# A change to a kernel

A Trainium2 kernel in raw Bass. Each change is traced through the code before it is run; then its result is given, and at the end why.

## The inputs

From the reference program:

~~~python
kernel_name = 'mk_adaln_attn_ffn_d2_seqx_r8_71c9fd'
~~~

The reference program's inputs, by name, type and shape:

~~~text
x: float32 [64, 32, 512]
itok_B_78_3631: int32 [64]
itok_B_0_4: int32 [64]
itok_B_6_15: int32 [64]
itok_B_0_7: int32 [64]
L0_cond_log_dt: float32 [32]
L0_cond_C: float32 [32, 64, 2]
L0_cond_log_A_real: float32 [32, 64]
L0_cond_A_imag: float32 [32, 64]
L0_cond_D: float32 [32]
L0_attn_wq: float32 [512, 6144]
L0_attn_wkv: float32 [512, 8256]
L0_attn_wo: float32 [4096, 512]
L0_cond2_weight: float32 [512, 512]
L0_cond2_bias: float32 [512]
L0_cond2_lora_A: float32 [5, 512, 32]
L0_cond2_lora_B: float32 [512, 32]
L0_ffn_w_gate: float32 [8, 170, 64]
L0_ffn_w_up: float32 [8, 170, 64]
L0_ffn_w_down: float32 [8, 64, 170]
L1_cond_base_weight: float32 [512, 512]
L1_cond_base_bias: float32 [512]
L1_cond_lora_A_w: float32 [32, 16, 512]
L1_cond_lora_B_w: float32 [32, 512, 16]
L1_attn_bv_q: float32 [4, 128]
L1_attn_bv_k: float32 [4, 128]
L1_attn_bv_v: float32 [4, 128]
L1_cond2_W: float32 [512, 512]
L1_cond2_Wr: float32 [8, 512]
L1_cond2_A: float32 [8, 16, 512]
L1_cond2_B: float32 [8, 512, 16]
L1_ffn_W_base: float32 [512, 512]
L1_ffn_b_base: float32 [512]
L1_ffn_W_router: float32 [8, 512]
L1_ffn_b_router: float32 [8]
L1_ffn_lora_A: float32 [8, 512, 16]
L1_ffn_lora_B: float32 [8, 16, 512]
~~~

## The kernel

This version passes the check below. Parts that the changes do not touch are left out, as marked.

~~~python
from contextlib import ExitStack
import numpy as np
import concourse.bass as bass
from concourse import mybir
F32 = mybir.dt.float32
F32R = mybir.dt.float32r
I32 = mybir.dt.int32
U32 = mybir.dt.uint32
ACT = mybir.ActivationFunctionType
ALU = mybir.AluOpType
AX_X = mybir.AxisListType.X
P = 128
BATCH, SEQ, DIM = 64, 32, 512
TOK = BATCH * SEQ
KC = DIM // P
TT = 512
NT = TOK // TT
SUBS = TT // P
BPT = TT // SEQ
HEADS, DH, DQ = 32, 128, 192
GH = 2
# ... lines 22 to 24 left out
QOFF, KOFF, VOFF, OOFF = 0, KC * GH * DH, 2 * KC * GH * DH, 3 * KC * GH * DH
NST = 64
LI, LJ = 16, 32
RROW = DIM + P
OCT, OH, OD = 8, 170, 64
HID = OCT * OH
HT = -(-HID // P)
LAB, LR = 5, 32
ADA, AR = 32, 16
NE, ER = 8, 16
# ... lines 35 to 38 left out
MAGIC = 12582912.0
LN2_HI, LN2_LO = 0.693359375, -2.12194440e-4
TWO_PI = (6.28125, 1.9350051879882812e-3, 3.019915978e-7)
PI_IN = 3.1415925
# ... lines 43 to 53 left out
def constant_table():
    p = np.arange(P)
    part = p // NST
    li = LJ * (LI - 1 - np.arange(LI))
    lj = LJ - 1 - np.arange(LJ)
    lags = np.concatenate([li, li, lj])
    quarter = np.zeros((P, 2 * LI + LJ))
    quarter[:, :LI] = (1 + part)[:, None]
    quarter[:, LI:2 * LI] = (2 + part)[:, None]
    quarter[:, 2 * LI:] = (1 - part)[:, None]
# ... lines 64 to 68 left out
    fields = {
        "lags": np.broadcast_to(lags, (P, len(lags))),
# ... lines 71 to 73 left out
        "causal_add": np.where(np.arange(SEQ)[None] <= q[:, None], 0.0, NEG),
# ... lines 75 to 79 left out
        "iota": np.broadcast_to(np.arange(NE), (P, NE)),
        "count": np.broadcast_to(1 + np.arange(NE), (P, NE)),
# ... lines 82 to 84 left out
    at, n = {}, 0
    for name, a in fields.items():
        at[name] = (n, n + a.shape[1])
        n += a.shape[1]
    return np.concatenate(list(fields.values()), 1).astype(np.float32), at
# ... lines 90 to 98 left out
def build_program(nc, t):
    _, CONST = constant_table()
    ctx = ExitStack()
    with ctx:
        def sb(stack, name, shape, dt=F32):
            return stack.enter_context(nc.sbuf_tensor(name, shape, dt))
        def sem(stack, name):
            return stack.enter_context(nc.semaphore(name))
        resid = sb(ctx, "resid", [P, KC, TOK])
        consts = sb(ctx, "consts", [P, t["consts"].shape[1]])
        psum = ctx.enter_context(nc.psum_tensor("psum", [P, 8, TT], F32))
        kernel_rows = nc.dram_tensor("kernel_rows", [SEQ, RROW], F32, kind="Internal").ap()
        def const(name):
            a, b = CONST[name]
            return consts[:, a:b]
        def mm3(pe, out, w, x, start, stop):
            pe.matmul(out, w[0], x[0], start=start, stop=False)
            pe.matmul(out, w[0], x[1], start=False, stop=False)
            return pe.matmul(out, w[1], x[0], start=False, stop=stop)
        attn = ctx.enter_context(ExitStack())
        y_hi = sb(attn, "y_hi", [P, KC, TOK], F32R)
        y_lo = sb(attn, "y_lo", [P, KC, TOK], F32R)
        wraw = sb(attn, "wraw", [P, GW])
        raw_loaded = [sem(attn, f"raw_loaded{i}") for i in range(NT)]
        s4d_and_convolution(nc, t, sb, sem, const, consts, resid, psum, kernel_rows, y_hi, y_lo, wraw, raw_loaded)
        attention(nc, t, sb, sem, const, mm3, resid, psum, y_hi, y_lo, wraw, raw_loaded)
        attn.close()
        octonion_ffn(nc, t, sb, sem, const, mm3, resid, psum)
        layer_one(nc, t, sb, sem, const, mm3, resid, psum)
# ... lines 128 to 141 stand in the diff
        theta = sb(ctx, "theta", [P, SEQ, NW])
        turns = sb(ctx, "turns", [P, SEQ, NW])
        mag = sb(ctx, "mag", [P, SEQ, LI + LJ])
        left = sb(ctx, "left", [P, SEQ, LI])
        right = sb(ctx, "right", [P, SEQ, LJ])
        skip = sb(ctx, "skip", [LI, SEQ * LJ])
        rows = sb(ctx, "rows", [LI, SEQ * LJ])
# ... lines 149 to 155 stand in the diff
        rows_ready, rows_stored = sem(ctx, "rows_ready"), sem(ctx, "rows_stored")
        hankel_in = [sem(ctx, f"hankel_in{i}") for i in range(NB)]
        hankel_free = sem(ctx, "hankel_free")
        mask_ready = sem(ctx, "mask_ready")
        conv_done, bank_free = sem(ctx, "conv_done"), sem(ctx, "bank_free")
        masked, y_hi_done, ymask_free = sem(ctx, "masked"), sem(ctx, "y_hi_done"), sem(ctx, "ymask_free")
        overlapping = bass.AP(tensor=kernel_rows.tensor, offset=0, ap=[[RROW, SEQ], [1, P], [1, DIM]])
        block = ctx.enter_context(nc.Block())
        @block.sync
        def _(sp):
            sp.dma_start(prm[:], t["s4d"]).then_inc(params_in, 16)
            sp.dma_start(consts[:], t["consts"]).then_inc(const_in, 16)
            sp.dma_start(skip[:], t["skip"]).then_inc(params_in, 16)
            sp.dma_start(lensi[:], t["lengths"]).then_inc(params_in, 16)
            sp.dma_start(kernel_rows[:, DIM:RROW], t["zeros"]).then_inc(rows_stored, 16)
            for c in range(KC):
                sp.dma_start(resid[:, c, :], t["xT"][c * P:(c + 1) * P, :]).then_inc(x_in, 16)
            for p in range(NT):
                sp.dma_start(wraw[:, p * PIECE:(p + 1) * PIECE],
                             t["attn_w"][0, :, p * PIECE:(p + 1) * PIECE]).then_inc(raw_loaded[p], 16)
            sp.wait_ge(rows_ready, 1)
# ... lines 177 to 287 stand in the diff
            then(dve.tensor_copy(lens[:], lensi[:]))
            for c in range(KC):
                ts(mask[:, c, :], lens[:], const("feature")[:, c:c + 1], None, ALU.is_gt)
# ... lines 291 to 367 stand in the diff
    NPJ, NTL = 6, 6
    ctx = ExitStack()
    with ctx:
        w_hi = [sb(ctx, f"w_hi{i}", [P, GW], F32R) for i in range(2)]
        w_lo = [sb(ctx, f"w_lo{i}", [P, GW], F32R) for i in range(2)]
        qT = sb(ctx, "qT", [P, GH, TT])
        kT = sb(ctx, "kT", [P, GH, TT])
        v_tok = sb(ctx, "v_tok", [P, SUBS, GH * DH])
        NBK = GH * SUBS
        sc = sb(ctx, "sc", [P, NBK, SEQ])
        ex = sb(ctx, "ex", [P, NBK, SEQ])
        stat = sb(ctx, "stat", [P, 3, NBK])
        probT = sb(ctx, "probT", [P, NBK, P])
        o_hi = sb(ctx, "o_hi", [P, GH, TT], F32R)
        o_lo = sb(ctx, "o_lo", [P, GH, TT], F32R)
        hi_split, lo_split = sem(ctx, "hi_split"), sem(ctx, "lo_split")
        cleared = sem(ctx, "cleared")
        proj_done, proj_free = sem(ctx, "proj_done"), sem(ctx, "proj_free")
        scores_done = sem(ctx, "scores_done")
        shifted, exp_done = sem(ctx, "shifted"), sem(ctx, "exp_done")
        prob_ready, soft_step = sem(ctx, "prob_ready"), sem(ctx, "soft_step")
        pv_done, out_done = sem(ctx, "pv_done"), sem(ctx, "out_done")
        o_hi_done, tail_free = sem(ctx, "o_hi_done"), sem(ctx, "tail_free")
        block = ctx.enter_context(nc.Block())
        def weight(par, off, n=P):
            return w_hi[par][:, off:off + n], w_lo[par][:, off:off + n]
        @block.sync
        def _(sp):
            with sp.Fori(1, GROUPS) as g:
                for p in range(NT):
                    sp.wait_ge(lo_split, g * NT + (p + 1 - NT))
                    sp.dma_start(wraw[:, p * PIECE:(p + 1) * PIECE],
                                 t["attn_w"][bass.ds(g, 1), :, p * PIECE:(p + 1) * PIECE]
                                 .rearrange("g p n -> (g p) n")).then_inc(raw_loaded[p], 16)
        def split_hi(act, group, par, p):
            act.wait_ge(raw_loaded[p], group * 16 + 16)
            act.activation(w_hi[par][:, p * PIECE:(p + 1) * PIECE], wraw[:, p * PIECE:(p + 1) * PIECE],
                           ACT.Copy).then_inc(hi_split, 1)
        @block.gpsimd
        def _(pool):
# ... lines 408 to 411 left out
            def split_lo(group, par, p):
                pool.wait_ge(hi_split, group * NT + (p + 1))
                cols = slice(p * PIECE, (p + 1) * PIECE)
                pool.tensor_tensor(w_lo[par][:, cols], wraw[:, cols], w_hi[par][:, cols].bitcast(F32),
                                   ALU.subtract).then_inc(lo_split, 1)
            for p in range(NT):
                split_lo(0, 0, p)
            with pool.Fori(0, TURNS - 1) as it:
                for j in range(STEPS):
                    split_lo(it * 2 + (j // NT + 1), (j // NT + 1) % 2, j % NT)
# ... lines 422 to 424 left out
        def _(act):
            def evac_proj(S, e, dst):
                bank = e % 3
                act.wait_ge(proj_done, S * NPJ + (e + 1))
                act.activation(dst, psum[:, bank, :], ACT.Copy).then_inc(proj_free, 1)
            def o_high(S, a):
                act.wait_ge(pv_done, S * GH + (a + 1))
                act.activation(o_hi[:, a, :], psum[:, 5 + a, :], ACT.Copy).then_inc(o_hi_done, 1)
            def steps(it, steps_of, last):
                for j in steps_of:
                    S = it * STEPS + j
# ... lines 436 to 440 left out
                    if not (last and j >= NT):
                        split_hi(act, it * 2 + (j // NT + 1), (j // NT + 1) % 2, j % NT)
# ... lines 443 to 449 left out
            act.sem_inc(proj_free, 3)
            act.wait_ge(cleared, 2)
            with act.Fori(0, TURNS - 1) as it:
                steps(it, range(STEPS), False)
# ... lines 454 to 457 left out
        def _(dve):
            NSOFT = 5
            def tail(S, tile):
                for a in range(GH):
                    dve.wait_ge(o_hi_done, S * GH + (a + 1))
                    dve.tensor_tensor(o_lo[:, a, :], psum[:, 5 + a, :], o_hi[:, a, :].bitcast(F32),
                                      ALU.subtract).then_inc(tail_free, 1)
                for m in range(KC):
                    bank = 5 + (GH + m) % 3
                    dve.wait_ge(out_done, S * KC + (m + 1))
                    part = resid[:, m, tile * TT:(tile + 1) * TT]
                    dve.tensor_tensor(part, psum[:, bank, :], part, ALU.add).then_inc(tail_free, 1)
            def softmax(S):
                n = [0]
                def then(ins):
                    n[0] += 1
                    ins.then_inc(soft_step, 1)
                    dve.wait_ge(soft_step, S * NSOFT + n[0])
                dve.wait_ge(scores_done, S + 1)
                blocks = psum[:, 3:5, :].rearrange("p a (s n) -> p (a s) n", n=P)
                for b in range(P // SEQ):
                    q = slice(b * SEQ, (b + 1) * SEQ)
                    ins = dve.scalar_tensor_tensor(
                        out=sc[q, :, :], in0=blocks[q, :, b * SEQ:(b + 1) * SEQ], scalar=SCALE0,
                        in1=const("causal_add")[q, :].unsqueeze(1).broadcast_to([SEQ, NBK, SEQ]),
                        op0=ALU.mult, op1=ALU.add)
                then(ins)
                top, total, inv = stat[:, 0, :], stat[:, 1, :], stat[:, 2, :]
                then(dve.tensor_reduce(top, sc[:], AX_X, ALU.max))
                dve.tensor_tensor(sc[:], sc[:], top.unsqueeze(2).broadcast_to([P, NBK, SEQ]),
                                  ALU.subtract).then_inc(shifted, 1)
                dve.wait_ge(exp_done, S + 1)
                then(dve.tensor_reduce(total, ex[:], AX_X, ALU.add))
                then(dve.reciprocal(inv, total))
                then(dve.tensor_tensor(ex[:], ex[:], inv.unsqueeze(2).broadcast_to([P, NBK, SEQ]), ALU.mult))
                for b in range(P // SEQ):
                    q = slice(b * SEQ, (b + 1) * SEQ)
                    ins = dve.transpose(probT[q, :, b * SEQ:(b + 1) * SEQ], ex[q, :, :])
                ins.then_inc(prob_ready, 1)
                assert n[0] == NSOFT
            dve.sem_inc(tail_free, 3)
            dve.wait_ge(cleared, 1)
            dve.sem_inc(prob_ready, 1)
            with dve.Fori(0, TURNS) as it:
                for j in range(STEPS):
                    tail(it * STEPS + j, (j - 1) % NT)
                    softmax(it * STEPS + j)
            tail(TURNS * STEPS, NT - 1)
        @block.tensor
        def _(pe):
# ... lines 508 to 510 left out
            def project(S, e, par, off, tile):
                bank = proj_bank(S, e)
                cols = slice(tile * TT, (tile + 1) * TT)
                for c in range(KC):
                    mm = mm3(pe, bank, weight(par, off + c * GH * DH), (y_hi[:, c, cols], y_lo[:, c, cols]),
                             c == 0, c == KC - 1)
                mm.then_inc(proj_done, 1)
            def values(S, e, par, tile, half):
                bank = proj_bank(S, e)
                for i in range(2):
                    at = tile * TT + (2 * half + i) * P
                    for c in range(KC):
                        out = bank[:, i * GH * DH:(i + 1) * GH * DH]
                        mm = mm3(pe, out, (y_hi[:, c, at:at + P], y_lo[:, c, at:at + P]),
                                 weight(par, VOFF + c * GH * DH, GH * DH), c == 0, c == KC - 1)
                mm.then_inc(proj_done, 1)
            def scores(S, a, e):
                pe.wait_ge(proj_free, S * NPJ + (3 + e + 1))
                for i in range(SUBS):
                    tok = slice(i * P, (i + 1) * P)
                    mm = pe.matmul(psum[:, 3 + a, tok], qT[:, a, tok], kT[:, a, tok], start=True, stop=True)
                if a == GH - 1:
                    mm.then_inc(scores_done, 1)
            def prob_times_v(S):
                for a in range(GH):
# ... lines 536 to 539 left out
                    for i in range(SUBS):
                        mm = pe.matmul(psum[:, 5 + a, i * P:(i + 1) * P], v_tok[:, i, a * DH:(a + 1) * DH],
                                       probT[:, a * SUBS + i, :], start=True, stop=True)
                    mm.then_inc(pv_done, 1)
            def output(S, par):
                pe.wait_ge(tail_free, S * NTL + (3 + GH))
                for m in range(KC):
                    pe.wait_ge(tail_free, S * NTL + (GH + m + 1))
                    for a in range(GH):
                        mm = mm3(pe, psum[:, 5 + (GH + m) % 3, :], weight(par, OOFF + a * DIM + m * P),
                                 (o_hi[:, a, :], o_lo[:, a, :]), a == 0, a == GH - 1)
                    mm.then_inc(out_done, 1)
            pe.wait_ge(cleared, 4)
            with pe.Fori(0, TURNS) as it:
                for j in range(STEPS):
                    S, par, tile = it * STEPS + j, j // NT, j % NT
                    if tile == 0:
                        pe.wait_ge(lo_split, it * (2 * NT) + (par + 1) * NT)
# ... lines 558 to 569 left out
def octonion_ffn(nc, t, sb, sem, const, mm3, resid, psum):
    ctx = ExitStack()
    with ctx:
        c2_hi, c2_lo = (sb(ctx, f"c2_{x}", [P, C2_COLS], F32R) for x in ("hi", "lo"))
# ... lines 574 to 576 left out
        label_i = sb(ctx, "label_i", [P, BATCH], I32)
        label_mask = sb(ctx, "label_mask", [P, 2, BATCH])
# ... lines 579 to 585 left out
        rank_done, masked, rank_hi_done, rank_ready = (sem(ctx, n) for n in ("rank_done", "masked", "rank_hi_done", "rank_ready"))
# ... lines 587 to 590 left out
        A_OFF, B_OFF = KC * DIM, KC * DIM + KC * 2 * P
# ... lines 592 to 600 left out
        with nc.Block() as block:
            @block.sync
            def _(sp):
                sp.dma_start(small[:, 0:4], t["c2_bias"]).then_inc(base_in, 16)
                sp.dma_start(base[:], t["oct_base"]).then_inc(base_in, 16)
                sp.dma_start(label_i[:], t["labels"]).then_inc(base_in, 16)
                sp.dma_start(c2_raw[:], t["c2_w"]).then_inc(weights_in, 16)
                for n, (w, c) in enumerate(TC):
                    if n >= 2:
                        sp.wait_ge(signed, n - 1)
                    sp.dma_start(raw[:, n % 2, :], t["oct_up"][w, c * P:(c + 1) * P, :]).then_inc(tern_in[n % 2], 16)
                for n, (a, b) in enumerate(TD, len(TC)):
                    sp.wait_ge(signed, n - 1)
                    sp.dma_start(raw[:, n % 2, 0:(b - a) * DIM].rearrange("p (a n) -> p a n", n=DIM),
# ... lines 615 to 617 left out
            def _(act):
                act.wait_ge(weights_in, 16)
                act.activation(c2_hi[:], c2_raw[:], ACT.Copy).then_inc(c2_hi_done, 1)
            @block.tensor
            def _(pe):
                pe.wait_ge(sums_ready, 1)
                pe.matmul(psum[:, 0, 0:3], const("ones"), small[:, 4:7],
                          start=True, stop=True).then_inc(sums_done, 1)
            @block.vector
            def _(dve):
                n = [0]
                def then(ins):
                    n[0] += 1
                    ins.then_inc(tern_step, 1)
                    dve.wait_ge(tern_step, n[0])
                dve.wait_ge(base_in, 48)
                then(dve.tensor_reduce(small[:, 4:7], base[:], AX_X, ALU.add, apply_absolute_value=True))
                dve.sem_inc(sums_ready, 1)
# ... lines 636 to 644 left out
                for k, (w, width) in enumerate([(w, HID) for w, _ in TC] + [(2, (b - a) * DIM) for a, b in TD]):
                    dve.wait_ge(tern_in[k % 2], 16 * (k // 2 + 1))
                    src = raw[:, k % 2, 0:width]
# ... lines 648 to 652 left out
                    dve.sem_inc(scale_ready, 1)
            @block.gpsimd
            def _(pool):
                pool.wait_ge(c2_hi_done, 1)
                pool.tensor_tensor(c2_lo[:], c2_raw[:], c2_hi[:].bitcast(F32), ALU.subtract).then_inc(c2_ready, 1)
# ... lines 658 to 677 left out
        with nc.Block() as block:
            @block.scalar
            def _(act):
                with act.Fori(0, NT) as tile:
                    for c in range(KC):
                        act.activation(x_hi[:, c, :], resid[:, c, bass.ds(tile * TT, TT)], ACT.Copy).then_inc(x_hi_done, 1)
                    for k in range(2):
                        act.wait_ge(masked, tile * 2 + (k + 1))
                        act.activation(rank_hi[:, k, :], rank[:, k, :], ACT.Copy).then_inc(rank_hi_done, 1)
# ... lines 687 to 689 left out
                    for h in range(HT):
# ... lines 691 to 695 left out
                        act.activation(h_hi[0:r, h % 2, :], hid[0:r, h % 2, :], ACT.Copy).then_inc(h_hi_done, 1)
            @block.vector
            def _(dve):
                dve.sem_inc(down_free, KC)
                with dve.Fori(0, NT) as tile:
                    for c in range(KC):
                        dve.wait_ge(x_hi_done, tile * KC + (c + 1))
                        dve.tensor_tensor(x_lo[:, c, :], resid[:, c, bass.ds(tile * TT, TT)],
                                          x_hi[:, c, :].bitcast(F32), ALU.subtract).then_inc(x_ready, 1)
                    for k in range(2):
                        dve.wait_ge(rank_done, tile * 2 + (k + 1))
                        own = label_mask[:, k, bass.ds(tile * BPT, BPT)].unsqueeze(2).broadcast_to([P, BPT, SEQ])
                        dve.tensor_tensor(rank[:, k, :].rearrange("p (b s) -> p b s", s=SEQ),
                                          psum[:, k, :].rearrange("p (b s) -> p b s", s=SEQ), own,
                                          ALU.mult).then_inc(masked, 1)
                        dve.wait_ge(rank_hi_done, tile * 2 + (k + 1))
                        dve.tensor_tensor(rank_lo[:, k, :], rank[:, k, :], rank_hi[:, k, :].bitcast(F32),
                                          ALU.subtract).then_inc(rank_ready, 1)
                    for m in range(KC):
                        dve.wait_ge(z_hi_done, tile * KC + (m + 1))
                        dve.scalar_tensor_tensor(out=z_lo[:, m, :], in0=psum[:, 4 + m, :], scalar=small[:, m:m + 1],
                                                 in1=z_hi[:, m, :].bitcast(F32), op0=ALU.add,
                                                 op1=ALU.subtract).then_inc(z_ready, 1)
                    for h in range(HT):
# ... lines 720 to 725 left out
                        dve.tensor_tensor(h_lo[0:r, h % 2, :], hid[0:r, h % 2, :], h_hi[0:r, h % 2, :].bitcast(F32),
                                          ALU.subtract).then_inc(h_ready, 1)
                    for m in range(KC):
                        dve.wait_ge(down_done, tile + 1)
                        part = resid[:, m, bass.ds(tile * TT, TT)]
                        dve.scalar_tensor_tensor(out=part, in0=psum[:, 4 + m, :], scalar=s_down, in1=part,
                                                 op0=ALU.mult, op1=ALU.add).then_inc(down_free, 1)
            @block.tensor
            def _(pe):
                with pe.Fori(0, NT) as tile:
                    for c in range(KC):
                        pe.wait_ge(x_ready, tile * KC + (c + 1))
                        x = x_hi[:, c, :], x_lo[:, c, :]
                        for k in range(2):
                            mm = mm3(pe, psum[:, k, :], c2(A_OFF + c * 2 * P + k * P), x, c == 0, c == KC - 1)
                            if c == KC - 1:
                                mm.then_inc(rank_done, 1)
# ... lines 743 to 748 left out
                    for k in range(2):
                        pe.wait_ge(rank_ready, tile * 2 + (k + 1))
                        for m in range(KC):
                            mm = mm3(pe, psum[:, 4 + m, :], c2(B_OFF + m * P), (rank_hi[:, k, :], rank_lo[:, k, :]),
# ... lines 753 to 755 left out
                    def gate_up(h):
                        r = min(P, HID - h * P)
                        for c in range(KC):
                            if h == 0:
                                pe.wait_ge(z_ready, tile * KC + (c + 1))
                            for w in range(2):
# ... lines 762 to 764 left out
                                mm = pe.matmul(out, wt, z_lo[:, c, :], start=False, stop=(c == KC - 1))
                        mm.then_inc(up_done, 1)
                    def down_product(h):
                        r = min(P, HID - h * P)
                        pe.wait_ge(h_ready, tile * HT + (h + 1))
                        for m in range(KC):
                            wt = down[0:r, h, m * P:(m + 1) * P]
                            pe.matmul(psum[:, 4 + m, :], wt, h_hi[0:r, h % 2, :], start=(h == 0), stop=False)
                            mm = pe.matmul(psum[:, 4 + m, :], wt, h_lo[0:r, h % 2, :], start=False, stop=(h == HT - 1))
# ... lines 774 to 780 left out
def layer_one(nc, t, sb, sem, const, mm3, resid, psum):
    ctx = ExitStack()
    with ctx:
        w_hi, w_lo = (sb(ctx, f"w1_{x}", [P, L1_COLS], F32R) for x in ("hi", "lo"))
        x_hi, x_lo = (sb(ctx, n, [P, KC, TT], F32R) for n in ("x1_hi", "x1_lo"))
        r_hi, r_lo = (sb(ctx, n, [P, KC, TT], F32R) for n in ("r_hi", "r_lo"))
        wide = sb(ctx, "wide", [P, KC, TT])
# ... lines 788 to 818 left out
        with nc.Block() as block:
            stage = [wide[:].rearrange("p a n -> p (a n)"), misc[:, 0:4, :].rearrange("p a n -> p (a n)")]
            @block.sync
            def _(sp):
# ... lines 823 to 830 left out
            def _(act):
# ... lines 832 to 835 left out
            def _(pool):
# ... lines 837 to 842 left out
            def _(pe):
# ... lines 844 to 847 left out
            def _(dve):
                n = [0]
                def then(ins):
                    n[0] += 1
                    ins.then_inc(prep_step, 1)
                    dve.wait_ge(prep_step, n[0])
# ... lines 854 to 879 left out
        with nc.Block() as block:
            @block.sync
            def _(sp):
# ... lines 883 to 888 left out
            def _(act):
# ... lines 890 to 924 left out
            def _(dve):
                def gate_chain(tile, first):
                    k = [0]
                    def then(*several):
                        for ins in several:
                            k[0] += 1
                            ins.then_inc(gate_step, 1)
                        dve.wait_ge(gate_step, tile * (NG + NS) + (first + k[0]))
# ... lines 933 to 939 left out
                def tt(then, out, a, b, op):
                    then(dve.tensor_tensor(out, a, b, op))
# ... lines 942 to 965 left out
                def sparsemax_gates(tile):
# ... lines 967 to 973 left out
                    src = srt
                    for d, dst in ((1, cum), (2, alt), (4, cum)):
                        then(dve.tensor_copy(dst[:, :, 0:d], src[:, :, 0:d]))
                        tt(then, dst[:, :, d:], src[:, :, d:], src[:, :, 0:NE - d], ALU.add)
                        src = dst
# ... lines 979 to 1055 left out
            def _(pe):
                def xs(c):
                    return x_hi[:, c, :], x_lo[:, c, :]
                with pe.Fori(0, NT) as tile:
                    for c in range(KC):
                        pe.wait_ge(x_ready, tile * 2 * KC + (c + 1))
                        for r in range(KC):
                            mm = mm3(pe, psum[:, r, :], wt("Ac", c * DIM + r * P), xs(c), c == 0, c == KC - 1)
# ... lines 1064 to 1069 left out
                    for r in range(KC):
                        pe.wait_ge(r_ready, tile * KC + (r + 1))
                        for m in range(KC):
                            mm = mm3(pe, psum[:, 4 + m, :], wt("Bc", r * DIM + m * P), (r_hi[:, r, :], r_lo[:, r, :]),
# ... lines 1074 to 1076 left out
                    def turn_and_score(m):
# ... lines 1078 to 1085 left out
                        for i in range(SUBS):
                            cols = slice(i * P, (i + 1) * P)
                            mm = pe.matmul(psum[:, 2 + m % 2, cols], bound[:, m % 2, cols], wide[:, m, cols], start=True, stop=True)
                        mm.then_inc(s_done, 1)
                    def attend(m):
                        pe.wait_ge(tok_done, tile * KC + (m + 1))
                        pe.wait_ge(att_done, tile * KC + (m + 1))
                        for i in range(SUBS):
                            cols = slice(i * P, (i + 1) * P)
                            mm = pe.matmul(psum[:, 4 + m, cols], tok[:, m % 2, cols], att[:, m % 2, cols], start=True, stop=True)
# ... lines 1096 to 1101 left out
                    for layer, (W, A, B, R) in enumerate((("W2", "A2", "B2", "R2"), ("Wf", "Af", "Bf", "Rf"))):
                        for c in range(KC):
# ... lines 1104 to 1107 left out
                            mm = mm3(pe, psum[:, 1, :], wt(A, c * P), xs(c), c == 0, c == KC - 1)
                        mm.then_inc(h_done, 1)
                        for i in range(SUBS):
                            cols = slice(i * P, (i + 1) * P)
                            at = (layer * SUBS + i) * NE
                            for c in range(KC):
                                mm = mm3(pe, psum[:, 0, at:at + NE], (x_hi[:, c, cols], x_lo[:, c, cols]),
# ... lines 1115 to 1128 left out
def kernel(**inputs):
# ... lines 1130 to 1165 left out
    j_of, _ = octonion_table()
# ... lines 1167 to 1201 left out
~~~

## The check

Each version is built for the chip and then run in the instruction-level simulator with its race detector on. The run must end, and the outputs must be finite and agree with the reference within bounds. A version can fail by a data race, a semaphore race, a deadlock, NaN or inf, wrong values, a read of memory that it has not written, or a refusal by the build. The simulator fills memory that was never written with NaN and refuses most reads of bytes that still belong to an earlier tile.

## Change 1, to the kernel above

~~~diff
--- before.py
+++ after.py
@@ -128,14 +128,49 @@
 def wait_apart(engine, semaphore, value, passed):
     engine.wait_ge(semaphore, value)
     engine.sem_inc(passed, 1)
+def chained(engine, semaphore):
+    n = [0]
+    def then(ins):
+        n[0] += 1
+        ins.then_inc(semaphore, 1)
+        engine.wait_ge(semaphore, n[0])
+    def tt(out, a, b, op):
+        then(engine.tensor_tensor(out, a, b, op))
+    def ts(out, a, s1, s2, op0, op1=None):
+        then(engine.tensor_scalar(out, a, s1, s2, op0, *(() if op1 is None else (op1,))))
+    def stt(out, a, s, b, op0, op1):
+        then(engine.scalar_tensor_tensor(out=out, in0=a, scalar=s, in1=b, op0=op0, op1=op1))
+    return then, tt, ts, stt
+def exp_minus_1(then, tt, ts, engine, x, em1, two_k, tmp):
+    t0, t1, t2 = tmp
+    ts(t0, x, 1.4426950408889634, MAGIC, ALU.mult, ALU.add)
+    ts(t0, t0, MAGIC, None, ALU.subtract)
+    ts(t2, t0, -LN2_HI, None, ALU.mult)
+    tt(t1, t2, x, ALU.add)
+    ts(t2, t0, -LN2_LO, None, ALU.mult)
+    tt(t1, t1, t2, ALU.add)
+    ts(t0, t0, 127.0, 8388608.0, ALU.add, ALU.mult)
+    then(engine.tensor_copy(two_k.bitcast(I32), t0))
+    ts(t2, t1, 1 / 40320.0, 1 / 5040.0, ALU.mult, ALU.add)
+    for c in (1 / 720.0, 1 / 120.0, 1 / 24.0, 1 / 6.0, 0.5, 1.0):
+        tt(t2, t2, t1, ALU.mult)
+        ts(t2, t2, c, None, ALU.add)
+    tt(t2, t2, t1, ALU.mult)
+    tt(t2, t2, two_k, ALU.mult)
+    ts(t0, two_k, 1.0, None, ALU.subtract)
+    tt(em1, t2, t0, ALU.add)
 def s4d_and_convolution(nc, t, sb, sem, const, consts, resid, psum, kernel_rows, y_hi, y_lo, wraw, raw_loaded):
     ctx = ExitStack()
     with ctx:
         NW = 2 * LI + LJ
         NB = 4
-        RND = TT // BATCH
+        PB, NCB = TT // (KC * BATCH), 4
         prm = sb(ctx, "prm", [P, 5, SEQ])
-        sk = sb(ctx, "sk", [P, 24, 2 * SEQ])
+        sk = sb(ctx, "sk", [P, 21, 2 * SEQ])
+        dt, ar = sk[:, 0, 0:SEQ], sk[:, 0, SEQ:]
+        ai, cr, ci = prm[:, 2, :], prm[:, 3, :], prm[:, 4, :]
+        da, db, inv = sk[:, 5, 0:SEQ], sk[:, 6, 0:SEQ], sk[:, 18, 0:SEQ]
+        ctr, cti = sk[:, 19, 0:SEQ], sk[:, 20, 0:SEQ]
         lensi = sb(ctx, "lensi", [P, BATCH], I32)
         lens = sb(ctx, "lens", [P, BATCH])
         mask = sb(ctx, "mask", [P, KC, BATCH])
@@ -149,7 +184,8 @@
         hankel = sb(ctx, "hankel", [P, NB, DIM])
         ymask = sb(ctx, "ymask", [P, 2, TT])
         params_in, x_in, const_in = sem(ctx, "params_in"), sem(ctx, "x_in"), sem(ctx, "const_in")
-        step = sem(ctx, "s4d_step")
+        step, pool_step = sem(ctx, "s4d_step"), sem(ctx, "pool_step")
+        small_ready, ct_ready = sem(ctx, "small_ready"), sem(ctx, "ct_ready")
         trig_ready, trig_done = sem(ctx, "trig_ready"), sem(ctx, "trig_done")
         mag_ready, mag_done = sem(ctx, "mag_ready"), sem(ctx, "mag_done")
         factors_ready, kernels_done = sem(ctx, "factors_ready"), sem(ctx, "kernels_done")
@@ -177,111 +213,59 @@
             sp.dma_start(kernel_rows[:, 0:DIM].rearrange("h (i j) -> i h j", i=LI),
                          rows[:].rearrange("i (h j) -> i h j", h=SEQ)).then_inc(rows_stored, 16)
             sp.wait_ge(rows_stored, 32)
-            with sp.Fori(0, SEQ // NB) as it:
+            def load_hankel(h, b):
+                src = overlapping[bass.ds(h, 1), :, :].rearrange("h p n -> (h p) n")
+                sp.dma_start(hankel[:, b, :], src).then_inc(hankel_in[b], 16)
+            for b in range(NB):
+                load_hankel(b, b)
+            with sp.Fori(1, SEQ // NB) as it:
                 for b in range(NB):
-                    sp.wait_ge(hankel_free, it * NB + (b + 1))
-                    h = it * NB + b
-                    src = overlapping[bass.ds(h, 1), :, :].rearrange("h p n -> (h p) n")
-                    sp.dma_start(hankel[:, b, :], src).then_inc(hankel_in[b], 16)
+                    used = hankel_free if b % PB < PB - 1 else conv_done
+                    sp.wait_ge(used, (it - 1) * (NB // PB) + (b // PB + 1))
+                    load_hankel(it * NB + b, b)
         @block.vector
         def _(dve):
-            n = [0]
-            def then(ins):
-                n[0] += 1
-                ins.then_inc(step, 1)
-                dve.wait_ge(step, n[0])
-            def tt(out, a, b, op):
-                then(dve.tensor_tensor(out, a, b, op))
-            def ts(out, a, s1, s2, op0, op1=None):
-                if op1 is None:
-                    then(dve.tensor_scalar(out, a, s1, None, op0))
-                else:
-                    then(dve.tensor_scalar(out, a, s1, s2, op0, op1))
-            def stt(out, a, s, b, op0, op1):
-                then(dve.scalar_tensor_tensor(out=out, in0=a, scalar=s, in1=b, op0=op0, op1=op1))
-            def expm1(x, em1, two_k, w, t0, t1, t2):
-                ts(t0, x, 1.4426950408889634, MAGIC, ALU.mult, ALU.add)
-                ts(t0, t0, MAGIC, None, ALU.subtract)
-                stt(t1, t0, -LN2_HI, x, ALU.mult, ALU.add)
-                stt(t1, t0, -LN2_LO, t1, ALU.mult, ALU.add)
-                ts(t0, t0, 127.0, 8388608.0, ALU.add, ALU.mult)
-                then(dve.tensor_copy(two_k.bitcast(I32), t0))
-                ts(t2, t1, 1 / 40320.0, 1 / 5040.0, ALU.mult, ALU.add)
-                for c in (1 / 720.0, 1 / 120.0, 1 / 24.0, 1 / 6.0, 0.5, 1.0):
-                    tt(t2, t2, t1, ALU.mult)
-                    ts(t2, t2, c, None, ALU.add)
-                tt(t2, t2, t1, ALU.mult)
-                tt(t2, t2, two_k, ALU.mult)
-                ts(t0, two_k, 1.0, None, ALU.subtract)
-                tt(em1, t2, t0, ALU.add)
+            then, tt, ts, stt = chained(dve, step)
+            def reduce_angle(out, x, k):
+                for part in TWO_PI:
+                    stt(out, k, -part, x if part == TWO_PI[0] else out, ALU.mult, ALU.add)
             dve.wait_ge(params_in, 48)
-            v = [sk[:, i, 0:SEQ] for i in range(24)]
-            wide = [sk[:, i, :] for i in range(20, 24)]
             logs = prm[:, 0:2, :].rearrange("p a h -> p (a h)")
-            expm1(logs, wide[3], wide[2], 2 * SEQ, wide[0], wide[1], sk[:, 19, :])
-            ts(wide[3], wide[3], 1.0, None, ALU.add)
-            dt, ar = sk[:, 23, 0:SEQ], sk[:, 23, SEQ:2 * SEQ]
-            ai, cr, ci = prm[:, 2, :], prm[:, 3, :], prm[:, 4, :]
-            da, db = v[0], v[1]
+            exp_minus_1(then, tt, ts, dve, logs, sk[:, 0, :], sk[:, 1, :], [sk[:, i, :] for i in (2, 3, 4)])
+            ts(sk[:, 0, :], sk[:, 0, :], 1.0, None, ALU.add)
             stt(da, ar, -1.0, dt, ALU.mult, ALU.mult)
             tt(db, ai, dt, ALU.mult)
-            def reduce_angle(out, x, k, c_ap=None):
-                for part in TWO_PI:
-                    stt(out, k, -part, x if part == TWO_PI[0] else out, ALU.mult, ALU.add)
+            ang, turn = sk[:, 7, :], sk[:, 2, :]
+            then(dve.tensor_copy(ang[:, 0:SEQ], db))
+            ts(ang[:, SEQ:], db, 0.5, None, ALU.mult)
+            ts(turn, ang, 0.15915494309189535, MAGIC, ALU.mult, ALU.add)
+            ts(turn, turn, MAGIC, None, ALU.subtract)
+            reduce_angle(ang, ang, turn)
+            ts(ang, ang, PI_IN, -PI_IN, ALU.min, ALU.max)
+            tt(sk[:, 3, 0:SEQ], ar, ar, ALU.mult)
+            tt(sk[:, 4, 0:SEQ], ai, ai, ALU.mult)
+            tt(sk[:, 3, 0:SEQ], sk[:, 3, 0:SEQ], sk[:, 4, 0:SEQ], ALU.add)
+            then(dve.reciprocal(inv, sk[:, 3, 0:SEQ]))
+            dve.sem_inc(small_ready, 1)
             dve.wait_ge(const_in, 16)
+            tt(mag[:], da.unsqueeze(2).broadcast_to([P, SEQ, LI + LJ]),
+               const("lags")[:, LI:].unsqueeze(1).broadcast_to([P, SEQ, LI + LJ]), ALU.mult)
+            dve.sem_inc(mag_ready, 1)
             tt(theta[:], db.unsqueeze(2).broadcast_to([P, SEQ, NW]),
                const("lags").unsqueeze(1).broadcast_to([P, SEQ, NW]), ALU.mult)
-            then(dve.tensor_tensor(mag[:], da.unsqueeze(2).broadcast_to([P, SEQ, LI + LJ]),
-                                   const("lags")[:, LI:].unsqueeze(1).broadcast_to([P, SEQ, LI + LJ]), ALU.mult))
-            dve.sem_inc(mag_ready, 1)
             stt(turns[:], theta[:], 0.15915494309189535,
                 const("turns").unsqueeze(1).broadcast_to([P, SEQ, NW]), ALU.mult, ALU.add)
             ts(turns[:], turns[:], MAGIC, MAGIC, ALU.add, ALU.subtract)
             reduce_angle(theta[:], theta[:], turns[:])
             tt(theta[:], theta[:], const("angles").unsqueeze(1).broadcast_to([P, SEQ, NW]), ALU.add)
             ts(theta[:], theta[:], PI_IN, -PI_IN, ALU.min, ALU.max)
-            ang, kk = sk[:, 2, :], sk[:, 3, :]
-            then(dve.tensor_copy(ang[:, 0:SEQ], db))
-            ts(ang[:, SEQ:], db, 0.5, None, ALU.mult)
-            ts(kk, ang, 0.15915494309189535, MAGIC, ALU.mult, ALU.add)
-            ts(kk, kk, MAGIC, None, ALU.subtract)
-            reduce_angle(ang, ang, kk)
-            ts(ang, ang, PI_IN, -PI_IN, ALU.min, ALU.max)
             dve.sem_inc(trig_ready, 1)
-            em1 = v[4]
-            expm1(da, em1, v[5], SEQ, v[6], v[7], v[8])
+            dve.wait_ge(mag_done, 1)
+            dve.wait_ge(ct_ready, 1)
             dve.wait_ge(trig_done, 2)
-            s1, s2 = sk[:, 9, 0:SEQ], sk[:, 9, SEQ:]
-            vers, e1r, e1i, cosb = v[10], v[11], v[12], v[13]
-            tt(vers, s2, s2, ALU.mult)
-            ts(cosb, vers, -2.0, 1.0, ALU.mult, ALU.add)
-            tt(e1r, em1, cosb, ALU.mult)
-            stt(e1r, vers, -2.0, e1r, ALU.mult, ALU.add)
-            stt(e1i, em1, 1.0, s1, ALU.add, ALU.mult)
-            ur, ui, a, b, inv = v[14], v[15], v[16], v[17], v[18]
-            tt(ur, cr, e1r, ALU.mult)
-            tt(a, ci, e1i, ALU.mult)
-            tt(ur, ur, a, ALU.subtract)
-            tt(ui, cr, e1i, ALU.mult)
-            tt(a, ci, e1r, ALU.mult)
-            tt(ui, ui, a, ALU.add)
-            tt(a, ar, ar, ALU.mult)
-            tt(b, ai, ai, ALU.mult)
-            tt(a, a, b, ALU.add)
-            then(dve.reciprocal(inv, a))
-            ctr, cti = v[19], v[20]
-            tt(a, ui, ai, ALU.mult)
-            tt(b, ur, ar, ALU.mult)
-            tt(a, a, b, ALU.subtract)
-            stt(ctr, a, 2.0, inv, ALU.mult, ALU.mult)
-            tt(a, ur, ai, ALU.mult)
-            tt(b, ui, ar, ALU.mult)
-            tt(a, a, b, ALU.add)
-            stt(cti, a, -2.0, inv, ALU.mult, ALU.mult)
             tt(left[:], theta[:, :, 0:LI], ctr.unsqueeze(2).broadcast_to([P, SEQ, LI]), ALU.mult)
             tt(turns[:, :, 0:LI], theta[:, :, LI:2 * LI], cti.unsqueeze(2).broadcast_to([P, SEQ, LI]), ALU.mult)
             tt(left[:], left[:], turns[:, :, 0:LI], ALU.add)
-            dve.wait_ge(mag_done, 1)
             tt(left[:], left[:], mag[:, :, 0:LI], ALU.mult)
             tt(right[:], theta[:, :, 2 * LI:], mag[:, :, LI:], ALU.mult)
             dve.sem_inc(factors_ready, 1)
@@ -291,77 +275,98 @@
             dve.wait_ge(kernels_done, 1)
             tt(rows[:], psum[0:LI, 0:2, :].rearrange("p b n -> p (b n)"), skip[:], ALU.add)
             dve.sem_inc(rows_ready, 1)
-            dve.sem_inc(bank_free, 8)
-            with dve.Fori(0, SEQ // (2 * RND)) as it:
-                for r in range(2):
-                    for L in range(KC):
-                        k = r * KC + L
-                        dve.wait_ge(conv_done, it * 8 + (k + 1))
-                        dve.wait_ge(ymask_free, it * 8 + (k + 1))
-                        dve.tensor_tensor(
-                            ymask[:, k % 2, :].rearrange("p (s b) -> p s b", b=BATCH),
-                            psum[:, k, :].rearrange("p (s b) -> p s b", b=BATCH),
-                            mask[:, L, :].unsqueeze(1).broadcast_to([P, RND, BATCH]),
-                            ALU.mult).then_inc(masked, 1)
-                        dve.wait_ge(masked, it * 8 + (k + 1))
-                        dve.sem_inc(bank_free, 1)
+            dve.sem_inc(bank_free, NCB)
+            with dve.Fori(0, SEQ // (PB * NCB)) as it:
+                for k in range(NCB):
+                    dve.wait_ge(conv_done, it * NCB + (k + 1))
+                    dve.wait_ge(ymask_free, it * NCB + (k + 1))
+                    dve.tensor_tensor(ymask[:, k % 2, :].rearrange("p (s n) -> p s n", s=PB),
+                                      psum[:, k, :].rearrange("p (s n) -> p s n", s=PB),
+                                      mask[:].rearrange("p c b -> p (c b)").unsqueeze(1)
+                                      .broadcast_to([P, PB, KC * BATCH]), ALU.mult).then_inc(masked, 1)
+                    dve.wait_ge(masked, it * NCB + (k + 1))
+                    dve.sem_inc(bank_free, 1)
         @block.scalar
         def _(act):
+            act.wait_ge(small_ready, 1)
+            act.activation(sk[:, 8, :], sk[:, 7, :], ACT.Sin).then_inc(trig_done, 1)
             act.wait_ge(mag_ready, 1)
             act.activation(mag[:], mag[:], ACT.Exp).then_inc(mag_done, 1)
             act.wait_ge(trig_ready, 1)
             act.activation(theta[:], theta[:], ACT.Sin).then_inc(trig_done, 1)
-            act.activation(sk[:, 9, :], sk[:, 2, :], ACT.Sin).then_inc(trig_done, 1)
-            with act.Fori(0, SEQ // (2 * RND)) as it:
-                for r in range(2):
-                    for L in range(KC):
-                        k = r * KC + L
-                        act.wait_ge(masked, it * 8 + (k + 1))
-                        dst = y_hi[:, L, :].rearrange("p (b s) -> p s b", s=SEQ)[:, bass.ds(it * 16 + r * RND, RND), :]
-                        act.activation(dst, ymask[:, k % 2, :].rearrange("p (s b) -> p s b", b=BATCH),
-                                       ACT.Copy).then_inc(y_hi_done, 1)
+            with act.Fori(0, SEQ // (PB * NCB)) as it:
+                for k in range(NCB):
+                    act.wait_ge(masked, it * NCB + (k + 1))
+                    for s in range(PB):
+                        dst = y_hi[:].rearrange("p c (b s) -> p c b s", s=SEQ)[:, :, :, bass.ds(it * (PB * NCB) + (k * PB + s), 1)]
+                        act.activation(dst.rearrange("p c b s -> p c (b s)"), ymask[:, k % 2, s * KC * BATCH:(s + 1) * KC * BATCH]
+                                       .rearrange("p (c b) -> p c b", c=KC), ACT.Copy).then_inc(y_hi_done, 1)
         @block.gpsimd
         def _(pool):
+            then, tt, ts, _ = chained(pool, pool_step)
+            pool.wait_ge(small_ready, 1)
+            em1, vers, e1r, e1i, cosb, ur, ui, a, b = (sk[:, i, 0:SEQ] for i in range(9, 18))
+            exp_minus_1(then, tt, ts, pool, da, em1, vers, [e1r, e1i, cosb])
+            pool.wait_ge(trig_done, 1)
+            s1, s2 = sk[:, 8, 0:SEQ], sk[:, 8, SEQ:]
+            tt(vers, s2, s2, ALU.mult)
+            ts(vers, vers, -2.0, None, ALU.mult)
+            ts(cosb, vers, 1.0, None, ALU.add)
+            tt(e1r, em1, cosb, ALU.mult)
+            tt(e1r, e1r, vers, ALU.add)
+            ts(e1i, em1, 1.0, None, ALU.add)
+            tt(e1i, e1i, s1, ALU.mult)
+            tt(ur, cr, e1r, ALU.mult)
+            tt(a, ci, e1i, ALU.mult)
+            tt(ur, ur, a, ALU.subtract)
+            tt(ui, cr, e1i, ALU.mult)
+            tt(a, ci, e1r, ALU.mult)
+            tt(ui, ui, a, ALU.add)
+            tt(a, ui, ai, ALU.mult)
+            tt(b, ur, ar, ALU.mult)
+            tt(a, a, b, ALU.subtract)
+            tt(a, a, inv, ALU.mult)
+            ts(ctr, a, 2.0, None, ALU.mult)
+            tt(a, ur, ai, ALU.mult)
+            tt(b, ui, ar, ALU.mult)
+            tt(a, a, b, ALU.add)
+            tt(a, a, inv, ALU.mult)
+            ts(cti, a, -2.0, None, ALU.mult)
+            pool.sem_inc(ct_ready, 1)
             pool.sem_inc(ymask_free, 2)
-            with pool.Fori(0, SEQ // (2 * RND)) as it:
-                for r in range(2):
-                    for L in range(KC):
-                        k = r * KC + L
-                        pool.wait_ge(y_hi_done, it * 8 + (k + 1))
-                        where = bass.ds(it * 16 + r * RND, RND)
-                        hi = y_hi[:, L, :].bitcast(F32).rearrange("p (b s) -> p s b", s=SEQ)[:, where, :]
-                        lo = y_lo[:, L, :].rearrange("p (b s) -> p s b", s=SEQ)[:, where, :]
-                        pool.tensor_tensor(lo, ymask[:, k % 2, :].rearrange("p (s b) -> p s b", b=BATCH),
-                                           hi, ALU.subtract).then_inc(ymask_free, 1)
+            with pool.Fori(0, SEQ // (PB * NCB)) as it:
+                for k in range(NCB):
+                    for s in range(PB):
+                        pool.wait_ge(y_hi_done, it * (PB * NCB) + (k * PB + s + 1))
+                        at = bass.ds(it * (PB * NCB) + (k * PB + s), 1)
+                        hi = y_hi[:].bitcast(F32).rearrange("p c (b s) -> p c b s", s=SEQ)[:, :, :, at].rearrange("p c b s -> p c (b s)")
+                        lo = y_lo[:].rearrange("p c (b s) -> p c b s", s=SEQ)[:, :, :, at].rearrange("p c b s -> p c (b s)")
+                        ins = pool.tensor_tensor(lo, ymask[:, k % 2, s * KC * BATCH:(s + 1) * KC * BATCH]
+                                                 .rearrange("p (c b) -> p c b", c=KC), hi, ALU.subtract)
+                    ins.then_inc(ymask_free, 1)
         @block.tensor
         def _(pe):
-            pe.sem_inc(hankel_free, NB)
             pe.wait_ge(factors_ready, 1)
             for h in range(SEQ):
                 mm = pe.matmul(psum[0:LI, h // 16, (h % 16) * LJ:(h % 16 + 1) * LJ],
                                left[:, h, :], right[:, h, :], start=True, stop=True)
             mm.then_inc(kernels_done, 1)
             pe.wait_ge(x_in, 16 * KC)
-            with pe.Fori(0, SEQ // (2 * RND)) as it:
-                for r in range(2):
-                    for L in range(KC):
-                        pe.wait_ge(bank_free, it * 8 + (r * KC + L + 1))
-                    for s in range(RND):
-                        h = r * RND + s
-                        pe.wait_ge(hankel_in[h % NB], it * (16 * 2 * RND // NB) + 16 * (h // NB + 1))
-                        for L in range(KC):
-                            for m in range(L + 1):
-                                w0 = (KC - 1 - (L - m)) * P
-                                u = resid[:, m, :].rearrange("p (b s) -> p s b", s=SEQ)[:, bass.ds(it * 16 + h, 1), :]
-                                mm = pe.matmul(psum[:, r * KC + L, s * BATCH:(s + 1) * BATCH],
-                                               hankel[:, h % NB, w0:w0 + P], u.rearrange("p a b -> p (a b)"),
-                                               start=(m == 0), stop=(m == L))
-                            if s == RND - 1:
-                                mm.then_inc(conv_done, 1)
-                        if s < RND - 1:
+            with pe.Fori(0, SEQ // (PB * NCB)) as it:
+                for k in range(NCB):
+                    pe.wait_ge(bank_free, it * NCB + (k + 1))
+                    for s in range(PB):
+                        h = k * PB + s
+                        pe.wait_ge(hankel_in[h % NB], it * (16 * PB * NCB // NB) + 16 * (h // NB + 1))
+                        for d in range(KC):
+                            n = KC - d
+                            u = resid[:].rearrange("p c (b s) -> p c b s", s=SEQ)[:, 0:n, :, bass.ds(it * (PB * NCB) + h, 1)]
+                            a = (s * KC + d) * BATCH
+                            mm = pe.matmul(psum[:, k, a:a + n * BATCH], hankel[:, h % NB, (KC - 1 - d) * P:(KC - d) * P],
+                                           u.rearrange("p c b s -> p c (b s)"), start=(d == 0), stop=(d == KC - 1))
+                        if s < PB - 1:
                             mm.then_inc(hankel_free, 1)
-                        else:
-                            pe.drain().then_inc(hankel_free, 1)
+                    mm.then_inc(conv_done, 1)
 def attention(nc, t, sb, sem, const, mm3, resid, psum, y_hi, y_lo, wraw, raw_loaded):
     STEPS = 2 * NT
     TURNS = GROUPS // 2
~~~

### Trace

1. The diff, hunk by hunk.
 - Adds helpers `chained` and `exp_minus_1`, with every `stt` of the old `expm1` split into `ts` plus `tt`.
 - Sets `PB = 512 // 256 = 2`, `NCB = 4`; `sk` goes from 24 to 21 rows; names `dt, ar, da, db, inv, ctr, cti` point at rows 0, 5, 6, 18, 19, 20.
 - Adds semaphores `pool_step`, `small_ready`, `ct_ready`.
 - sync: four unguarded `hankel` loads, then `Fori(1, 8)` waiting on `hankel_free` or `conv_done`.
 - vector: small setup, `mag`, `theta`; the coefficient chain leaves for gpsimd; the convolution masking uses banks 0 to 3.
 - scalar: small Sin first, then Exp, then large Sin; `y_hi` is written per sequence position.
 - gpsimd: new chain on `sk` rows 9 to 20; `y_lo` per position.
 - tensor: one bank holds two heads `h`, four matmuls per head of widths 256, 192, 128, 64; the drain and the initial `hankel_free` increment go.

2. Helper arithmetic. `t2 = -LN2_HI*t0`, `t1 = t2 + x`, `t2 = -LN2_LO*t0`, `t1 += t2` equals the old reduction. `t0` becomes (k+127)*2^23, copied as an int32 into `two_k`. For k near 0 it is 127*2^23, about 1.07e9, below 2^31. `t2*two_k + (two_k - 1)` is exp minus 1. Every instruction waits for its own count, n = 1, 2, ..., on a semaphore used by one engine only. On gpsimd that wait closes read-after-write.

3. Row map of `sk`. The first call has em1 = row 0, two_k = row 1, temporaries 2, 3, 4. `logs` is 64 wide, so `dt` is row 0 columns 0:32 and `ar` columns 32:64, in the order of the old row 23. Then `da` row 5, `db` row 6, `ang` row 7, `turn` row 2, squares rows 3 and 4, `inv` row 18. Nine names in `range(9, 18)` match nine on the left; `ctr`, `cti` are rows 19 and 20, the last of 21. All are written before they are read.

4. Does vector write anything gpsimd or scalar reads after `small_ready`? gpsimd reads `da`, `ar`, `inv`, `prm`; scalar reads row 7. After `dve.sem_inc(small_ready, 1)`, vector writes `mag`, `theta`, `turns`, `left`, `right`, `lens`, `mask`, `rows`, `ymask`. No `sk` row is among them. The increment follows a `then` wait on `reciprocal`, so all rows have landed. `prm` is covered by `dve.wait_ge(params_in, 48)` before it, three DMAs of 16.

5. `trig_done`. Scalar's small Sin makes it 1, its theta Sin makes it 2. The queue is strict FIFO on ScalarE, and gpsimd's `wait_ge(trig_done, 1)` needs row 8. The second Sin stands behind the first on the same engine, so it cannot supply the first count. Vector waits `mag_done` 1, `ct_ready` 1, `trig_done` 2 before `left`. The vector wait that stood before row 9, `trig_done` 2, stays, now before `left`; gpsimd has its own wait, `trig_done` 1, with the chain. No cycle: scalar waits only on vector's earlier increments, gpsimd on vector and scalar.

6. Values of the chain. `vers = -2*s2^2`, `cosb = 1 + vers`, `e1r = em1*cosb + vers`, `e1i = (em1+1)*s1`. `ctr = 2*(ui*ai - ur*ar)*inv`; `cti = -2*(ur*ai + ui*ar)*inv`. All equal the old forms. gpsimd operands are all SBUF, so its ban from PSUM is not touched.

7. Convolution mapping. For d, `n = 4-d`, input chunks 0..n-1 go to columns `(s*4+d)*64` onward, so chunk m lands in output block L = m+d. The weight slice `(3-d)*P` equals the old `(KC-1-(L-m))*P`. For s=0 the columns are 0:256, 64:256, 128:256, 192:256; s=1 adds 256, ending at 512: one bank exactly.

8. Does `start=(d == 0)` accumulate rightly? d=0 clears the bank's bits and writes all 256 columns, setting their bits; d=1 to 3 write subsets with bits set, so they add. At s=1 the start clears the bits of the first half too. The Trainium skill's PSUM page says only bits are cleared, not data, and the s=0 group has issued its last matmul, so its sums stay. `stop` is given only on the last 64 columns; the same page says `last_mm` has no observable effect. Finite and right.

9. Bank reuse. `bank_free` starts at 4; it=0 waits 1..4; it=1,k=0 waits 5, met after vector's first masked read is complete; it=3,k=3 waits 16 of an eventual 20. The initial 4 comes after the `rows` read of banks 0 and 1 has been waited. `conv_done` is raised by the last matmul of s=1, so vector never reads a bank PE is filling.

10. Hankel slots. Loads of h 0..3 follow `rows_stored` 32. In `Fori(1, 8)` at it=1: b=0 waits `hankel_free` 1 (h=0), b=1 waits `conv_done` 1 (h=1), b=2 `hankel_free` 2 (h=2), b=3 `conv_done` 2 (h=3). At it=4: b=0 waits 7, which is the seventh pair, h=12; slot 0 last held h=12. At it=7: 13 and 14, h=24 to 27. PE waits `it*32 + 16*(h//4+1)`: it=0,h=4 needs 32; it=3,h=7 needs 128 = 8 loads. Each slot has one DMA in flight, because its reload follows a matmul that waited for the previous full count. Matmuls complete in program order, so the d=3 increment covers d=0..2, and the drain is not missed.

11. `ymask`. `ymask_free` starts at 2; vector waits `it*4+k+1`, so k=2 needs 3, raised after gpsimd's k=0,s=1. Can gpsimd's s=0 read still run? Each core takes its share of s=1 after finishing s=0, and completion joins all eight cores; scalar's reads precede through `y_hi_done`. gpsimd waits `it*8 + k*2 + s + 1`, and scalar raises exactly 8 per trip, 32 in all.

12. `y_hi` access. Scalar may write position s+1 while gpsimd reads position s. The patterns interleave with step 32 elements at different offsets, so no byte is shared. Position `it*8 + k*2 + s` covers 0..31 once, for all c and b.

13. Shapes. `resid` as `p c b s`, slice size 1 at the end, merges to `p c (b s)`: a count-1 dim folded, as the removed `p a b -> p (a b)` folded one in front. Moving operand [128, n, 64] has 256 elements at most against 256 output columns. Mask flattened is (c b), 256 wide, broadcast over s, matching the bank layout. How the builder compares a three-dim operand with a flat output is not printed, but counts agree.

14. Weighing. No fault is found. The riskiest new accesses are the nested accumulation over shrinking columns, closed by `start=(d == 0)` on the full 256 columns, and the slot reload closed by `used = hankel_free if b % PB < PB - 1 else conv_done`. The remaining doubt is in the builder's view handling and the interleaved `y_hi` patterns. The forecast is a pass.

Verdict before the run: it passes the check (chance of passing: 83 in 100).

### Result

The version passed the check.

## Why change 1 passed

A near version deadlocked:

~~~text
DeadlockException: Deadlock detected!
simulate(): machine quiescent with 5 timeline(s) still parked — deadlock:
  Core 0: PE waits for SP, SP waits for PE.
  The program has branches, so an instruction said to be still to come may never run.
  Core 0: PE is stuck at I-5470 (FusedRegOps, just before kernel.py:363): hankel_in1 (Sem120) is 0 and must be >= 16. SP I-94 (DMACopy, kernel.py:222) would add 16, but comes 1 instruction after I-5445, where SP is stuck.
[cut]
~~~

From that version to this one:

~~~diff
--- before.py
+++ after.py
@@ -214,11 +214,14 @@
                          rows[:].rearrange("i (h j) -> i h j", h=SEQ)).then_inc(rows_stored, 16)
             sp.wait_ge(rows_stored, 32)
-            with sp.Fori(0, SEQ // NB) as it:
+            def load_hankel(h, b):
+                src = overlapping[bass.ds(h, 1), :, :].rearrange("h p n -> (h p) n")
+                sp.dma_start(hankel[:, b, :], src).then_inc(hankel_in[b], 16)
+            for b in range(NB):
+                load_hankel(b, b)
+            with sp.Fori(1, SEQ // NB) as it:
                 for b in range(NB):
-                    sp.wait_ge(*((hankel_free, it * (NB // PB) + (b // PB + NB // PB)) if b % PB < PB - 1 else
-                                 (conv_done, it * (NB // PB) + (b // PB + 1))))
-                    h = it * NB + b
-                    src = overlapping[bass.ds(h, 1), :, :].rearrange("h p n -> (h p) n")
-                    sp.dma_start(hankel[:, b, :], src).then_inc(hankel_in[b], 16)
+                    used = hankel_free if b % PB < PB - 1 else conv_done
+                    sp.wait_ge(used, (it - 1) * (NB // PB) + (b // PB + 1))
+                    load_hankel(it * NB + b, b)
         @block.vector
         def _(dve):
@@ -344,5 +347,4 @@
         @block.tensor
         def _(pe):
-            pe.sem_inc(hankel_free, NB)
             pe.wait_ge(factors_ready, 1)
             for h in range(SEQ):
~~~

The change drops the `hankel_free` increment on the drain, and the last head of each bank has none. After it, `hankel_free` counts only heads with even slot index, and slots 1 and 3 are released by `conv_done`, whose increments come only from finished banks. The first loads therefore need nothing to wait on. `for b in range(NB): load_hankel(b, b)` issues them freely, and `with sp.Fori(1, SEQ // NB)` waits `(it - 1) * 2 + (b // 2 + 1)`. At it=1 the four waits are 1, 1, 2, 2, which are heads 0, 1, 2, 3, the previous holders.

The near version waited in trip 0 too. At b=0 it needed `hankel_free` 2, met by the initial `pe.sem_inc(hankel_free, NB)` of 4. At b=1 it needed `conv_done` 1, with no initial credit. That count comes from the last matmul of k=0, which includes h=1, and h=1 waits `hankel_in[1]` at 16, supplied by the load behind the wait. The message names this cycle: PE stuck on `hankel_in1` at 0, with I-94, which would add 16, one instruction after I-5445, where SP is parked. It does not print SP's semaphore; `conv_done` follows from the code.

By count, the near version's `hankel_free` wait at it=1, b=0 was 4, already met by the credit, so that wait by itself guarded nothing. That trip was not run. The deciding rule, that a wait must not need work behind it, comes from the code.

On a chip. No chip run of this version is shown, and a pass in the simulator leaves that open.

The trace in hindsight. The forecast was right. Step 10 decided it: its waits at it=1, 4 and 7 recount to 1, 1, 2, 2, then 7, then 13 and 14, each the previous holder of the slot, and it starts from the loads placed ahead of the loop. Step 13 left open how the builder compares a three-dim operand with a flat output; the pass settles that for the build and the simulator. Step 8's accumulation across shrinking columns agrees with the simulated values, and its account of cleared bits rests on the Trainium skill's PSUM page.

To carry over. When a buffer-release wait moves to a semaphore raised only after several buffers are consumed, run the first trip by hand: the first fill of each slot must need no count that its own load makes possible, and the waits passed before a later load must cover the previous holder, which a count met by initial credits alone does not.
